# A change to a kernel

A Trainium2 kernel in Tile for eight cores. Each change is traced through the code before it is run; then its result is given, and at the end why.

## The inputs

From the reference program:

~~~python
kernel_name = 'mk_sandwich_d1_jaxref_r4_68d77b'
~~~

The reference program's inputs, by name, type and shape, before any split over the cores:

~~~text
L0_attn_x: bfloat16 [2, 4096, 256]
L0_attn_W_in: bfloat16 [256, 1024]
L0_attn_conv_w: bfloat16 [512, 1, 4]
L0_attn_conv_b: bfloat16 [512]
L0_attn_W_xproj: bfloat16 [512, 48]
L0_attn_W_dt: bfloat16 [16, 512]
L0_attn_b_dt: bfloat16 [512]
L0_attn_A_log: bfloat16 [512, 16]
L0_attn_D_skip: bfloat16 [512]
L0_attn_W_out: bfloat16 [512, 256]
L0_ffn_router: bfloat16 [256, 8]
L0_ffn_experts_gate: bfloat16 [8, 256, 128]
L0_ffn_experts_up: bfloat16 [8, 256, 128]
L0_ffn_experts_down: bfloat16 [8, 128, 256]
L0_ffn_shared_gate: bfloat16 [256, 256]
L0_ffn_shared_up: bfloat16 [256, 256]
L0_ffn_shared_down: bfloat16 [256, 256]
~~~

## The kernel

This version passes the check below. Parts that the changes do not touch are left out, as marked.

~~~python
import numpy as np
import concourse.bass as bass
import concourse.tile as tile
from concourse import mybir
from concourse.masks import make_identity
from concourse.expressions import smax
from collections import defaultdict
from contextlib import ExitStack
BF = mybir.dt.bfloat16
F32 = mybir.dt.float32
ALU = mybir.AluOpType
AF = mybir.ActivationFunctionType
NCH = 4
CH = 1024
TT = 128
EPS = 1e-5
EO = (0, 1, 2, 3, 8, 9, 4, 5, 6, 7)
DAB = 8
TOL = 0.3
DELTA = 0.15
COLS = 3500
WARM = 26
LAT = 0.12
ENG = mybir.EngineType
def input_shard_spec():
    q = ("core_b", "hbm")
    return {
        "L0_attn_W_dt": (None, q),
        "L0_attn_b_dt": (q,),
        "L0_attn_A_log": (q, None),
        "L0_attn_D_skip": (q,),
    }
class Vt:
    def __init__(self, mk, tag=None, bufs=0):
        self.mk, self.tag, self.bufs = mk, tag, bufs
        self.t = mk() if tag is None and mk is not None else None
        self.alloc = tag is None
        self.ops, self.writers = [], []
    def __getitem__(self, k):
        return self.t[k]
class Half:
    def __init__(self, v, b):
        self.v, self.b = v, b
    def __getitem__(self, k):
        return self.v.t[:, self.b][k]
class Op:
    pass
class Sched:
    def __init__(self):
        self.ops = []
    def __call__(self, eng, cost, fn, r=(), w=(), key=0.0, after=(), dma=0.0, lat=0.0):
        o = Op()
# ... lines 53 to 56 left out
        o.fn, o.key, o.dma, o.lat, o.fin, o.users = fn, key, dma, lat, None, []
        r = [v.v if isinstance(v, Half) else v for v in r]
        w = [v.v if isinstance(v, Half) else v for v in w]
        o.vts = list(dict.fromkeys(r + w))
        deps = set(a for a in after if a is not None)
        for v in r:
            deps.update(v.writers)
        for v in o.vts:
            v.ops.append(o)
        for v in w:
            v.writers.append(o)
        deps.discard(o)
        o.deps = deps
        self.ops.append(o)
        return o
    def run(self):
        free, tags = {}, {}
        dmafree = 0.0
        left = list(self.ops)
        for o in left:
            o.nd = len(o.deps)
        for o in left:
            for d in o.deps:
                d.users.append(o)
            if o.prev is not None:
                o.nd += 1
                o.prev.users.append(o)
        ready = [o for o in left if o.nd == 0]
        nleft = len(left)
        def slot(o):
            t = 0.0
            for v in o.vts:
                if not v.alloc:
                    q = tags.setdefault(v.tag, [])
                    if len(q) >= v.bufs:
                        for u in q[len(q) - v.bufs].ops:
                            if u.fin is None:
                                return None
                            t = max(t, u.fin + LAT)
            return t
        pe, started, cur, lock = [], False, None, 0
        while nleft:
            best, cand, crit = {}, [], {}
            for o in ready:
                if o.tset is not None and o.tset != cur or o.settab and lock:
                    continue
                t = slot(o)
# ... lines 104 to 119 left out
            for e, st, o, c in cand:
                if not o.crit and st + c > crit.get(e, 1e9) + TOL:
                    continue
                sc = (o.key, st)
                if st <= emn[e] + DELTA and (e not in best or sc < best[e][0]):
                    best[e] = (sc, st, o, c)
            assert best, [(o.fn, o.key) for o in ready]
# ... lines 127 to 139 left out
            for v in o.vts:
                if not v.alloc:
                    v.alloc = True
                    tags[v.tag].append(v)
                    v.t = v.mk()
            if e == "T":
# ... lines 146 to 151 left out
                else:
                    o.fn()
                pe.append((st + c, o.cols if o.cols is not None else c * 1950))
            elif len(o.alts) > 1:
                o.fn(e)
# ... lines 157 to 167 left out
            for u in o.users:
                u.nd -= 1
                if u.nd == 0:
                    ready.append(u)
        return max(o.fin for o in self.ops)
def kernel(tc, ins, outs):
    nc = tc.nc
    V, G, S, T, Y = nc.vector, nc.gpsimd, nc.scalar, nc.tensor, nc.sync
# ... lines 176 to 180 left out
    xd = [nc.dram_tensor(f"xd{c}", [96, 2, 8, 64], BF) for c in range(NCH)]
    db = nc.dram_tensor("db", [128, 8, 1024], BF)
    od = [nc.dram_tensor(f"od{c}", [8, 128, 512], BF) for c in range(NCH)]
    with ExitStack() as es:
# ... lines 185 to 188 left out
        work = es.enter_context(tc.sbuf_pool(name="work", bufs=2))
# ... lines 190 to 194 left out
        uz2 = [const.tile([128, 8, 256], BF, name=f"uzr{c}") for c in range(2)]
        dg2 = [const.tile([128, 8, 1024], BF, name=f"dgr{c}") for c in range(2)]
        uz_r = [uz2[c % 2] for c in range(NCH)]
        dg_r = [dg2[c % 2] for c in range(NCH)]
        yg_r = [const.tile([128, 8, TT], BF, name=f"ygr{c}") for c in range(NCH)]
        xt = [const.tile([128, 2, 256], BF, name=f"xt{c}") for c in range(NCH)]
        xh = const.tile([48, 256], BF, name="xh")
        hmask = const.tile([48, 1], F32, name="hmask")
        xv = x.rearrange("b (c g t) d -> c g t b d", c=NCH, g=2)
        ENGS = {"V": V, "G": G, "S": S}
        O = Sched()
        NS = 16 * NCH
        BB = (0, 1)
        FG = ((0, 512), (512, 512), (1024, 256))
        def C(mk):
            return Vt(mk)
        def W(shape, dt, name, bufs=2, pool=work, tag=None):
            tag = tag or name
            return Vt(lambda: pool.tile(shape, dt, name=name, tag=tag, bufs=bufs), (pool.name if hasattr(pool, "name") else id(pool), tag), bufs)
        def PG(shape, dt, name):
            return Vt(lambda: psg.tile(shape, dt, name=name, tag="g"), "psg", 2)
        def PD(shape, dt, name):
            return Vt(lambda: psd.tile(shape, dt, name=name, tag="dbu"), "psd", 2)
        def D(q, cost, dma, fn, r=(), w=(), key=0.0, after=()):
            return O(q, cost, fn, r, w, key, after, dma=dma)
        class Mark:
            def __init__(self):
                self.writers, self.ops, self.alloc = [], [], True
        XT = [Mark() for _ in range(NCH)]
        XH, HM = Mark(), Mark()
        def load_x(c, key):
            for g in range(2):
                D("Y", .4, .2, lambda g=g: Y.dma_start(out=xt[c][g * 64:(g + 1) * 64], in_=xv[c, g, bass.ds(pid * 64, 64)]), w=[XT[c]], key=key)
# ... lines 228 to 234 left out
        W_in_sb = C(lambda: work.tile([128, 2, 512], BF, name="W_in_sb", tag="dA", bufs=DAB))
        D("S", .1, .8, lambda: S.dma_start(out=W_in_sb[:], in_=ins["L0_attn_W_in"][:, 0:512].rearrange("(k p) c -> p k c", p=128)), w=[W_in_sb], key=-100)
        cw = C(lambda: work.tile([128, 512, 4], BF, name="cw", tag="dA", bufs=DAB))
        D("G", .5, 1.5, lambda: G.dma_start(out=cw[:], in_=ins["L0_attn_conv_w"].rearrange("c o k -> (o c k)").partition_broadcast(128)), w=[cw], key=-101)
        def ctile(shape, dt, name):
            return C(lambda: const.tile(shape, dt, name=name))
# ... lines 241 to 260 left out
        DBZ = Mark()
        def mkid():
            make_identity(nc, ident[:])
# ... lines 264 to 276 left out
        def load_late(after):
            D("Y", .6, .8, lambda: Y.dma_start(out=Wout[:], in_=ins["L0_attn_W_out"].rearrange("(j p) m -> p j m", p=128)), w=[Wout], key=-1, after=after)
            D("Y", .6, .1, lambda: Y.dma_start(out=Wr[:], in_=ins["L0_ffn_router"].rearrange("(k p) e -> p k e", p=128)), w=[Wr], key=-1, after=after)
            for w, (en, sn) in enumerate((("L0_ffn_experts_gate", "L0_ffn_shared_gate"), ("L0_ffn_experts_up", "L0_ffn_shared_up"))):
                for k in range(2):
                    D("Y", .6, .8, lambda w=w, k=k, en=en: Y.dma_start(out=Wgu[:, w, k, 0:1024].rearrange("p (e f) -> p e f", e=8),
                                                                       in_=ins[en][:, k * 128:(k + 1) * 128, :].rearrange("e p f -> p e f")), w=[Wgu], key=1.5, after=after)
                D("Y", .6, .4, lambda w=w, sn=sn: Y.dma_start(out=Wgu[:, w, :, 1024:1280], in_=ins[sn].rearrange("(k p) f -> p k f", p=128)), w=[Wgu], key=1.5, after=after)
            D("Y", .6, 1.5, lambda: Y.dma_start(out=Wd[:, 0:8, :], in_=ins["L0_ffn_experts_down"].rearrange("e p h -> p e h")), w=[Wd], key=2.5, after=after)
            D("Y", .6, .4, lambda: Y.dma_start(out=Wd[:, 8:10, :], in_=ins["L0_ffn_shared_down"].rearrange("(k p) h -> p k h", p=128)), w=[Wd], key=2.5, after=after)
        for i in range(8):
            w4o = O({"V": .62, "G": 1.15}, 0, lambda e, i=i: ENGS[e].tensor_tensor(W4[:, i // 2, i % 2, :], W_in_sb[:, i % 2, 0:512], cw[:, :, i // 2], ALU.mult),
              r=[W_in_sb, cw], w=[W4], key=-70 + i)
# ... lines 290 to 294 left out
        O("V", .1, lambda: V.tensor_copy(cb32[:], cb16[:]), r=[cb16], w=[cb32], key=-68)
        for k0, s0 in ((0, 32), (32, 0), (64, 0)):
            O("V", .1, lambda k0=k0, s0=s0: V.tensor_copy(Wx96[:, :, k0:k0 + 16], Wx[:, :, s0:s0 + 16]), r=[Wx, Wx96], w=[Wx96], key=-60)
        O("V", .1, lambda: V.tensor_copy(bd32[:], bd16[:]), r=[bd16], w=[bd32], key=-30)
        O("V", .1, lambda: V.tensor_copy(ds32[:], ds16[:]), r=[ds16], w=[ds32], key=-29)
        O("V", .1, lambda: V.tensor_scalar(Ddiag[:], ident[:], ds32[:, 0:1], None, ALU.mult), r=[ds32, ident], w=[Ddiag], key=-28)
        win, blk = defaultdict(list), defaultdict(list)
        expon, blkon = {}, {}
        EXPSET, SILUSET, SPSET = "natural_log_exp_and_others", "silu_and_others", "softplus"
        def tab(name, key, after):
            o = O("S", 1.28, lambda: S.preload_act_table_set(name), key=key, after=after)
            o.settab = name
            return o
        def A(cost, fn, w, **kw):
            hold = w is not None and w != "any"
            o = O("S", cost, fn, after=list(kw.pop("after", ())) + ([expon.get(w)] if hold else []), w=kw.pop("wr", ()), **kw)
            o.tset = EXPSET
            if hold:
                win[w].append(o)
            return o
        def B(cost, fn, w, on, **kw):
            o = O("S", cost, fn, after=list(kw.pop("after", ())) + [on], w=kw.pop("wr", ()), **kw)
            blk[w].append(o)
            return o
        class LN:
            def __init__(self, name, key, w, p=128):
                self.st = W([128, 2, 6], F32, name + "st", tag="lnst", bufs=6)
                self.mv = W([128, 2, 2], F32, name + "mv", tag="lnmv", bufs=6)
                self.rs = W([128, 2, 1], F32, name + "rs", tag="lnrs", bufs=6)
                self.nb = W([128, 2, 1], F32, name + "nb", tag="lnnb", bufs=6)
                self.key, self.w, self.p = key, w, p
            def stats(self, i, src, dep):
                p = self.p
                def f():
                    V.bn_stats(self.st[:p, i, :], src())
                    V.bn_aggr(self.mv[:p, i, :], self.st[:p, i, :])
                O("V", .44, f, r=dep, w=[self.st, self.mv], key=self.key)
            def rstd(self, i0=0, i1=2, nb=True):
                p = self.p
                def f():
                    S.activation(self.rs[:p, i0:i1], self.mv[:p, i0:i1, 1:2], AF.Ln, bias=epst[:p, 0:1])
                    S.activation(self.rs[:p, i0:i1], self.rs[:p, i0:i1], AF.Exp, scale=-0.5)
                if self.w == "G":
                    def pv():
                        G.tensor_tensor(self.rs[:p, i0:i1], self.mv[:p, i0:i1, 1:2], mhalf[:p, i0:i1], ALU.pow)
                    O("V", .07, lambda: V.tensor_scalar(self.mv[:p, i0:i1, 1:2], self.mv[:p, i0:i1, 1:2], EPS, None, ALU.add), r=[self.mv], w=[self.mv], key=self.key + .05)
                    return O("G", .6, pv, r=[self.mv, mhalf], w=[self.rs], key=self.key + .1)
                if self.w is None:
                    def pw():
                        G.tensor_scalar(self.rs[:p, i0:i1], self.mv[:p, i0:i1, 1:2], EPS, None, ALU.add)
                        G.tensor_tensor(self.rs[:p, i0:i1], self.rs[:p, i0:i1], mhalf[:p, i0:i1], ALU.pow)
                    return O("G", 1.0, pw, r=[self.mv, mhalf], w=[self.rs], key=self.key + .1)
                o = A(.5, f, self.w, r=[self.mv, epst], wr=[self.rs], key=self.key + .1)
                if nb:
                    def g():
                        V.scalar_tensor_tensor(self.nb[:, i0:i1], self.mv[:, i0:i1, 0:1], -1.0, self.rs[:, i0:i1], ALU.mult, ALU.mult)
                    O("V", .08, g, r=[self.mv, self.rs], w=[self.nb], key=self.key + .2)
                return o
            def cent(self, i, dst, src, r, w):
                return O("V", .34, lambda: V.tensor_scalar(dst(), src(), self.mv[:self.p, i, 0:1], None, ALU.subtract), r=list(r) + [self.mv], w=w, key=self.key + .2)
            def scale_add(self, i, dst, src, add, r, w, after=()):
                return O("V", .34, lambda: V.scalar_tensor_tensor(dst(), src(), self.rs[:self.p, i, 0:1], add(), ALU.mult, ALU.add), r=list(r) + [self.rs], w=w,
                         key=self.key + .3, after=after)
            def apply(self, engs, i, dst, src, r, w, key=None):
                p = self.p
                def f(e=None):
                    e = e or next(iter(engs))
                    if e == "V":
                        V.tensor_scalar(dst(), src(), self.mv[:p, i, 0:1], self.rs[:p, i, 0:1], ALU.subtract, ALU.mult)
                    elif e == "S":
                        S.activation(dst(), src(), AF.Identity, scale=self.rs[:p, i, 0:1], bias=self.nb[:p, i, 0:1])
                    else:
                        G.tensor_scalar(dst(), src(), self.rs[:p, i, 0:1], self.nb[:p, i, 0:1], ALU.mult, ALU.add)
                rr = list(r) + [self.mv, self.rs]
                if "S" in engs or "G" in engs:
                    rr.append(self.nb)
                return O(engs, 0, f, r=rr, w=w, key=self.key + .3 if key is None else key)
# ... lines 372 to 376 left out
        def send(i, dst, src, **kw):
            return i, dst, cc.remote_dma_broadcast_einops(dst, src, remote_sem=cc.sems[i], **kw)
        def recv(tok, **kw):
            i, dst, inc = tok
            cc.wait_inc(cc.sems[i], inc, acquire=[dst], **kw)
        ST = [dict() for _ in range(NCH)]
        def F_ln(c, k, w):
            st = ST[c]
            l = LN("l1", k, w)
            xn = W([128, 2, 256], BF, "xn")
# ... lines 387 to 392 left out
            def trp():
                for kk in range(2):
                    for b in BB:
                        T.transpose(tp[:, kk, b, :], xn[:, b, kk * 128:(kk + 1) * 128], ident[:])
# ... lines 397 to 400 left out
            O("V", .15, lambda: V.tensor_copy(xnT[:].rearrange("p k b g t -> p (k b) g t")[:, :, :, 0:3],
                                              haloT[:].rearrange("p k (b c g i) -> p (k b) c g i", b=2, c=NCH, g=2)[:, :, c]), r=[haloT], w=[xnT], key=k + .6)
        def F_proj(c, k, w, on):
            st = ST[c]
            us = st["us"] = W([128, 8, 2, 128], BF, "us")
            U, Z = st["U"], st["Z"] = Mark(), Mark()
            xnT = st["xnT"]
            usv = lambda: us[:].rearrange("p (b j) w t -> p j w b t", b=2)
            for i in range(4):
                ww, jj = divmod(i, 2)
                kk = k + i * .3 + (.6 if i >= 2 else 0)
                ps = PG([128, 2, 2, 128], F32, "fps") if not (c == 0 and i < 2) else PD([128, 2, 2, 2, 128], F32, "fpd")
                pv = (lambda ps=ps: ps[:]) if not (c == 0 and i < 2) else (lambda ps=ps: ps[:, 0])
                def mm(pv=pv, ww=ww, jj=jj, j2=0, ns=()):
                    ps = pv()
                    j = jj * 2 + j2
                    if ww == 0:
                        for n in ns:
                            T.matmul(ps[:, j2], W4[:, n // 2, n % 2, j * 128:(j + 1) * 128],
                                     xnT[:, n % 2].rearrange("p b g t -> p (b g) t")[:, :, n // 2:n // 2 + 64],
                                     start=(n == 0), stop=(n == 7))
                    else:
                        for q in range(2):
                            T.matmul(ps[:, j2], Wz[:, q, j * 128:(j + 1) * 128],
                                     xnT[:, q].rearrange("p b g t -> p (b g) t")[:, :, 3:67], start=(q == 0), stop=(q == 1))
# ... lines 426 to 442 left out
        def F_x(c, k):
            st = ST[c]
            us, U = st["us"], st["U"]
            us_ = us
            xp = PG([96, 2, 128], F32, "xp")
            def mx():
                usv = us[:].rearrange("p (b j) w t -> p j w b t", b=2)
                for j in range(4):
                    T.matmul(xp[:], Wx96[:, j, :], usv[:, j, 0], start=(j == 0), stop=(j == 3))
            O("T", .53, mx, r=[U, Wx96], w=[xp], key=k).vts.append(us)
            us.ops.append(O.ops[-1])
            pb = PG([128, 2, 16], F32, "pb")
            def mb():
                for b in BB:
                    for j in range(4):
                        T.matmul(pb[:, b, :], us[:, b * 4 + j, 0, :], Wx[:, j, 16:32], start=(j == 0), stop=(j == 3))
            O("T", .25, mb, r=[U, Wx], w=[pb], key=k + .1).vts.append(us)
            us.ops.append(O.ops[-1])
            xo = W([96, 2, 128], BF, "xo", bufs=1)
            xs = st["xs"] = W([96, 2, 4, 128], BF, "xs", bufs=1)
            bs = W([128, 2, 4, 16], BF, "bs")
            O("S", .4, lambda: S.copy(xo[0:64], xp[0:64]), r=[xp], w=[xo], key=k + .1)
            O("V", .34, lambda: V.tensor_tensor(xo[64:96], xp[64:96], xo[32:64], ALU.subtract), r=[xp, xo], w=[xo], key=k + .3)
            O("V", .36, lambda: V.tensor_copy(xs[:], xo[:].unsqueeze(2).to_broadcast([96, 2, 4, 128])), r=[xo], w=[xs], key=k + .35)
            O("S", .3, lambda: S.copy(bs[:], pb[:].unsqueeze(2).to_broadcast([128, 2, 4, 16])), r=[pb], w=[bs], key=k + .2)
            DB = st["DB"] = Mark()
            prev = ST[c - 1]["sd"] if c else None
            DBH = st["DBH"] = [Mark(), Mark()]
            for nh in range(2):
# ... lines 472 to 476 left out
        def F_send(c, k, gate, dgate=()):
            st = ST[c]
            XD, UZ, DG = st["XD"], st["UZ"], st["DG"] = Mark(), Mark(), [Mark(), Mark()]
            xs, us = st["xs"], st["us"]
# ... lines 481 to 490 left out
                da.append(O("G", .1, lambda: G.tensor_copy(dchk[:], dts[:, 0:1]), r=[dts], w=[dchk], key=k + .2))
# ... lines 492 to 502 left out
        def D_sp(c, k, w, on):
            st = ST[c]
            dl = st["delta"] = W([128, CH], F32, "delta")
            v = W([128, 8, 128], BF, "v", bufs=1)
            for hf in range(2):
                sl = slice(hf * 512, hf * 512 + 512)
                dp = PG([128, 512], F32, "dp")
                O("T", .27, lambda dp=dp, sl=sl: T.matmul(dp[:], Wdt[:], st["dts"][:, sl], start=True, stop=True), r=[st["dts"], Wdt], w=[dp], key=k, after=[on])
                B(.62, lambda dp=dp, sl=sl: S.activation(dl[:, sl], dp[:], AF.Softplus, bias=bd32[:, 0:1]), w, on, r=[dp, bd32], wr=[dl], key=k + .1)
                O({"V": .62} if c == 0 else {"G": 1.1}, 0,
                  lambda e="V" if c == 0 else "G", sl=sl, hf=hf: ENGS[e].tensor_tensor(v[:, :, hf * 64:hf * 64 + 64], dl[:, sl].rearrange("p (r t) -> p r t", r=8),
                                                              uz_r[c][:, :, hf * 64:hf * 64 + 64], ALU.mult), r=[dl, st["UZ"]], w=[v], key=k + 1)
            vp = PG([128, 8, 128], BF, "vp")
            def tr():
                for r in range(8):
                    T.transpose(vp[:, r, :], v[:, r, :], ident[:])
# ... lines 519 to 521 left out
        EXPO, CT, DA, DP, HP, HC, YA, HL = {}, {}, {}, {}, {}, {}, {}, {}
        HM_, CL, EX = {}, [None], [None]
        def E_chunk(c, n0, n1, w):
            dl = ST[c]["delta"]
            for n in range(n0, n1):
                dA = DA[16 * c + n] = W([128, CH], F32, "dA", bufs=DAB)
                A(1.06, lambda dA=dA, n=n: S.activation(dA[:], dl[:], AF.Exp, scale=Aneg[:, n:n + 1]), w, r=[dl, Aneg], wr=[dA], key=16 * c + n - 12)
                O.ops[-1].prev, EX[0] = EX[0], O.ops[-1]
        def S_chunk(c):
            st = ST[c]
            vT = st["vT"]
            yp = st["yp"] = Vt(lambda: psy.tile([128, 2, 512], F32, name="yp", tag="yp"), "yp", 1)
            hl = HL[c] = W([128, 16], BF, "hls")
            hm = HM_[c] = [Mark() for _ in range(8)]
            def dskip():
                for hf in BB:
                    T.matmul(yp[:, hf, :], Ddiag[:], uz_r[c][:, :, hf * 64:hf * 64 + 64], start=True, stop=False)
            YA = []
            ya = O("T", .53, dskip, r=[st["UZ"], Ddiag], w=[yp], key=16 * c + 1)
            for n in range(16):
                s = 16 * c + n
                if n % 2 == 0:
                    ct = CT[s // 2] = W([128, 2, CH], BF, "Cbc", bufs=3, pool=big)
                    if s == 0:
                        O("G", .1, lambda ct=ct: G.memset(ct[:, 0, 0:2], 0.0), w=[ct], key=-20, after=[ST[0]["sd"]])
                    cl = D("Y", .4, 1.6, lambda ct=ct, n=n: Y.dma_start(out=ct[:], in_=xd[c][n:n + 2].rearrange("n g r t -> n (g r t)").partition_broadcast(128)),
                      r=[st["XD"], ct], w=[ct], key=s - 3.5, after=[ST[0]["sd"]] if c == 0 else [])
                    cl.prev, CL[0] = CL[0], cl
                    h = HP[s // 2] = W([128, 2, CH], BF, "h", bufs=3, pool=big)
                dA = DA[s]
                dp = PD([128, 2, 512], F32, "dbu")
                def fill(nd=0, dp=dp, n=n):
                    for m in range(nd):
                        T.matmul(dp[:, 0, :], ident[:], zt[:, 0:512], start=True, stop=True)
                    dgv = dg_r[c][:].rearrange("p r (h t n) -> p r h n t", h=2, n=8)
                    for r in range(8):
                        for g in range(2):
                            T.matmul(dp[:, g, r * 64:r * 64 + 64], vT[g * 64:g * 64 + 64, r, :],
                                     dgv[g * 64:g * 64 + 64, r, n // 8, n % 8, :], start=True, stop=True)
# ... lines 561 to 563 left out
                O("V", 2.24, lambda h=h, dA=dA, dp=dp, n=n: V.tensor_tensor_scan(
                    h[:, n % 2, :], dA[:], dp[:].rearrange("p g f -> p (g f)"), 0.0 if c == 0 else hlp[:, n:n + 1], ALU.mult, ALU.add),
                  r=[dA, dp] + ([HM_[c - 1][n // 2]] if hlp else []), w=[h], key=s)
                if hlp:
                    O.ops[-1].vts.append(hlp)
                    hlp.ops.append(O.ops[-1])
                hc = W([128, CH], BF, "hc", bufs=3)
                if s == NS - 1:
                    for g in BB:
                        ho = O("V", .34, lambda g=g, hc=hc, h=h, ct=ct, n=n: V.tensor_tensor(hc[:, g * 512:(g + 1) * 512], h[:, n % 2, g * 512:(g + 1) * 512],
                                                                                      ct[:, n % 2, g * 512:(g + 1) * 512], ALU.mult), r=[h, ct], key=-100)
# ... lines 575 to 579 left out
                O({"G": 2.1, "V": .62}, 0, lambda e, hc=hc, h=h, ct=ct, n=n: ENGS[e].tensor_tensor(hc[:], h[:, n % 2, :], ct[:, n % 2, :], ALU.mult),
                  r=[h, ct], w=[hc], key=s + .1 if s < NS - 2 else -100).pen = {"V": 0.0 if s >= NS - 2 else 5.0}
                if n % 2 and c < NCH - 1:
                    O("S", .12, lambda h=h, n=n: S.copy(hl[:, n - 1:n + 1], h[:, :, CH - 1]), r=[h], w=[hm[n // 2]], key=s - 30)
                    O.ops[-1].vts.append(hl)
                    hl.ops.append(O.ops[-1])
                def yacc(hc=hc, n=n):
                    for hf in BB:
                        T.matmul(yp[:, hf, :], ident[:], hc[:, hf * 512:(hf + 1) * 512], start=False, stop=(n == 15))
# ... lines 589 to 591 left out
            for g in BB:
                O("V", .62, lambda g=g: V.tensor_tensor(yg[:, :, g * 64:g * 64 + 64], yp[:, g].rearrange("p (r t) -> p r t", r=8),
                                                   uz_r[c][:, :, 128 + g * 64:192 + g * 64], ALU.mult), r=[st["UZ"]] + ([] if YA else [yp]), w=[yg], key=k, after=YA[g:g + 1])
                st.setdefault("ygo", []).append(O.ops[-1])
                if YA:
                    O.ops[-1].vts.append(yp)
            YS, YR = Mark(), Mark()
            st["YR"] = YR
            def sy():
                st["ytok"] = send(5 * c + 2, yg_r[c][:], yg[:], rearrange="R p S t -> S p R t")
# ... lines 602 to 604 left out
        def P_a(c, k, w):
            st = ST[c]
            tail = c == NCH - 1
            op = (PD if tail else PG)([128, 2, 256], F32, "op")
            def mo(b):
                for q in range(4):
                    T.matmul(op[:, b, :], yg_r[c][:, b * 4 + q, :], Wout[:, q, :], start=(q == 0), stop=(q == 3))
            if tail:
                x1 = st["x1"] = W([128, 2, 256], F32, "x1")
                xn2 = W([128, 2, 256], BF, "xn2", bufs=1)
                xc = W([128, 2, 256], F32, "xc", bufs=1)
                MO, X1, XN = ([Mark(), Mark()] for _ in range(3))
                st["XN"] = XN
                l2 = [LN("l2", k + b, w) for b in BB]
                l3 = [LN("l3", k + b + 2, w) for b in BB]
                for b in BB:
                    O("T", .53, lambda b=b: mo(b), r=[st["YR"], Wout], w=[MO[b]], key=k).vts.append(op)
                    op.ops.append(O.ops[-1])
                for b in BB:
                    l2[b].stats(b, lambda b=b: op[:, b, :], [MO[b]])
                    op.ops.append(O.ops[-1])
                    l2[b].rstd(b, b + 1, nb=False)
                    oc = l2[b].cent(b, lambda b=b: xc[:, b, :], lambda b=b: op[:, b, :], [MO[b]], [])
                    oc.vts.append(xc)
                    op.ops.append(oc)
                    oa = l2[b].scale_add(b, lambda b=b: x1[:, b, :], lambda b=b: xc[:, b, :], lambda b=b: xt[c][:, b, :], [XT[c]], [X1[b]], after=[oc])
                    oa.vts += [xc, x1]
                    l2r1 = oa
                    x1.writers.append(oa)
                    l3[b].stats(b, lambda b=b: x1[:, b, :], [X1[b]])
                    st["l3r", b] = l3[b].rstd(b, b + 1, nb=False)
                    l3[b].apply({"V": .34}, b, lambda b=b: xn2[:, b, :], lambda b=b: x1[:, b, :], [X1[b]], [XN[b]]).vts.append(xn2)
                st["xn2"] = xn2
                dummy([l2r1], 8, k + 1)
                return
            for b in BB:
                O("T", .53, lambda b=b: mo(b), r=[st["YR"], Wout], w=[op], key=k)
                O.ops[-1].tset, O.ops[-1].lock = EXPSET, 1
            l2 = LN("l2", k + .5, w)
            for b in BB:
                l2.stats(b, lambda b=b: op[:, b, :], [op])
            st["l2r"] = l2.rstd(nb=True)
            st["l2r"].lock = -2
            x1 = st["x1"] = W([128, 2, 256], F32, "x1")
            for b in BB:
                l2.apply({"S": .5}, b, lambda b=b: x1[:, b, :], lambda b=b: op[:, b, :], [op], [x1])
            for b in BB:
                O("G", .65, lambda b=b: G.tensor_tensor(x1[:, b, :], x1[:, b, :], xt[c][:, b, :], ALU.add), r=[x1, XT[c]], w=[x1], key=k + 1)
            l3 = LN("l3", k + 1.5, w)
            xn2 = W([128, 2, 256], BF, "xn2", bufs=1)
            for b in BB:
                l3.stats(b, lambda b=b: x1[:, b, :], [x1])
            l3.rstd(nb=True)
            for b in BB:
                l3.apply({"S": .5}, b, lambda b=b: xn2[:, b, :], lambda b=b: x1[:, b, :], [x1], [xn2])
            st["xn2"] = xn2
        def dummy(after, n, key):
            yp = ST[NCH - 1]["yp"]
            def f():
                for _ in range(n):
                    T.matmul(yp[:, 0, :], ident[:], zt[:, 0:512], start=True, stop=True)
            o = O("T", .27 * n, f, r=[ident, zt], key=key, after=list(after) + ST[NCH - 1]["ygo"])
            yp.ops.append(o)
        def P_b(c, k, w):
            st = ST[c]
            xn2 = st["xn2"]
            tail = c == NCH - 1
            XM = st["XM"] = [Mark(), Mark()]
            xT = st["xT"] = W([128, 2, 2, 128], BF, "xT", bufs=1)
            tp = PG([128, 2, 2, 128], BF, "tp2")
            for bs in ((0,), (1,)) if tail else (BB,):
                def tr(bs=bs):
                    for q in range(2):
                        for b in bs:
                            T.transpose(tp[:, q, b, :], xn2[:, b, q * 128:(q + 1) * 128], ident[:])
                tro = O("T", .17 * len(bs), tr, r=[st["XN"][bs[0]]] if tail else [xn2], w=[tp], key=k + 2)
                if tail:
                    tro.vts.append(xn2)
                    if bs[0]:
                        dummy([tro], 2, k + 2)
                    tpo = O("V", .2, lambda b=bs[0]: V.tensor_copy(xT[:, :, b, :], tp[:, :, b, :]), w=[xT, XM[bs[0]]], key=k + 2.1, after=[tro])
                    tpo.vts.append(tp)
                    tp.ops.append(tpo)
                else:
                    O("S", .62, lambda: S.copy(xT[:], tp[:]), r=[tp], w=[xT], key=k + 2.1)
            if tail:
                lg = PG([128, 2, 8], F32, "lg")
                m8, sh = W([128, 2, 8], F32, "m8"), W([128, 2, 8], F32, "sh", bufs=1)
                lgs, ex, sm = W([128, 2, 8], F32, "lgs"), W([128, 2, 8], F32, "ex"), W([128, 2], F32, "sm")
                rc, co = W([128, 2], F32, "rc"), W([128, 2, 8], F32, "co")
                st["co"] = co
                CO = st["CO"] = [Mark(), Mark()]
                SHM, EXM = [Mark(), Mark()], [Mark(), Mark()]
                for b in BB:
                    def ml(b=b):
                        for q in range(2):
                            T.matmul(lg[:, b, :], xT[:, q, b, :], Wr[:, q, :], start=(q == 0), stop=(q == 1))
                    mo_ = O("T", .13, ml, r=[XM[b], Wr], w=[lg], key=k + 2.2)
                    def rt(b=b):
                        V.tensor_copy(lgs[:, b, :], lg[:, b, :])
                        V.max(m8[:, b, :], lgs[:, b, :])
                        V.tensor_scalar(sh[:, b, :], lgs[:, b, :], m8[:, b, 0:1], None, ALU.subtract)
                    ro = O("V", .3, rt, w=[SHM[b]], key=k + 2.3, after=[mo_])
                    ro.vts += [lg, lgs, m8, sh]
                    lg.ops.append(ro)
                    po = O("G", 1.5, lambda b=b: G.tensor_tensor(ex[:, b, :], efull[:, b, :], sh[:, b, :], ALU.pow), r=[efull, SHM[b]], w=[EXM[b]], key=k + 2.4)
                    po.vts += [ex, sh]
                for b in BB:
                    def rco(b=b):
                        V.tensor_reduce(sm[:, b:b + 1], ex[:, b, :], mybir.AxisListType.X, ALU.add)
                        V.reciprocal(rc[:, b:b + 1], sm[:, b:b + 1])
                        V.scalar_tensor_tensor(co[:, b, :], lgs[:, b, :], m8[:, b, 1:2], ex[:, b, :], ALU.is_ge, ALU.mult)
                        V.tensor_scalar(co[:, b, :], co[:, b, :], rc[:, b:b + 1], None, ALU.mult)
                    O("V", .4, rco, r=[EXM[b]], w=[CO[b], co], key=k + 2.6).vts += [sm, rc, ex]
                return
            lg = PG([128, 2, 8], F32, "lg")
            def ml():
                for b in BB:
                    for q in range(2):
                        T.matmul(lg[:, b, :], xT[:, q, b, :], Wr[:, q, :], start=(q == 0), stop=(q == 1))
            O("T", .25, ml, r=[xT, Wr], w=[lg], key=k + 2.2)
            m8, nm = W([128, 2, 8], F32, "m8"), W([128, 2], F32, "nm")
            lgs, ex, sm = W([128, 2, 8], F32, "lgs"), W([128, 2, 8], F32, "ex"), W([128, 2], F32, "sm")
            rc, co = W([128, 2], F32, "rc"), W([128, 2, 8], F32, "co")
            st["co"] = co
            def rt():
                V.tensor_copy(lgs[:], lg[:])
                for b in BB:
                    V.max(m8[:, b, :], lgs[:, b, :])
                V.tensor_scalar(nm[:].unsqueeze(2), m8[:, :, 0:1], -1.0, None, ALU.mult)
            O("V", .4, rt, r=[lg], w=[lgs, m8, nm], key=k + 2.3)
            def rx():
                for b in BB:
                    S.activation(ex[:, b, :], lgs[:, b, :], AF.Exp, bias=nm[:, b:b + 1], accum_out=sm[:, b:b + 1])
            st["rx"] = A(.6, rx, w, r=[lgs, nm], wr=[ex, sm], key=k + 2.4)
            def rco():
                V.reciprocal(rc[:], sm[:])
                for b in BB:
                    V.scalar_tensor_tensor(co[:, b, :], lgs[:, b, :], m8[:, b, 1:2], ex[:, b, :], ALU.is_ge, ALU.mult)
                for b in BB:
                    V.tensor_scalar(co[:, b, :], co[:, b, :], rc[:, b:b + 1], None, ALU.mult)
            O("V", .45, rco, r=[ex, sm, lgs, m8], w=[co, rc], key=k + 2.6)
        def P_gate(c, k, w, on):
            st = ST[c]
            xT = st["xT"]
            tail = c == NCH - 1
            for b in BB:
                st["sg", b] = W([128, 1280], BF, "sg")
            for fi in range(3):
                f0, fn = FG[fi]
                if tail:
                    gp = PD([128, 2, 512], F32, "gpt") if fi < 2 else PG([128, 2, 256], F32, "gpu")
                for b in BB:
                    if not tail:
                        gp = PG([128, 512], F32, "gp")
                    sg = st["sg", b]
                    gv = (lambda gp=gp, b=b, fn=fn: gp[:, b, 0:fn]) if tail else (lambda gp=gp, fn=fn: gp[:, 0:fn])
                    kk = k + .2 * (b * 3 + fi)
                    def mg(gv=gv, b=b, f0=f0, fn=fn):
                        for q in range(2):
                            T.matmul(gv(), xT[:, q, b, :], Wgu[:, 0, q, f0:f0 + fn], start=(q == 0), stop=(q == 1))
                    O("T", .53 * fn / 512, mg, r=[st["XM"][b] if tail else xT, Wgu], w=[gp], key=kk, after=[] if tail else [on])
                    B(.2 + .43 * fn / 512, lambda gv=gv, sg=sg, f0=f0, fn=fn: S.activation(sg[:, f0:f0 + fn], gv(), AF.Silu), w, on, r=[gp], wr=[sg], key=kk + .1)
        def P_up(c, k, kb=1.0):
            st = ST[c]
            tail = c == NCH - 1
            xT, co = st["xT"], st["co"]
            for b in BB:
                sg = st["sg", b]
                ups = []
                kk = k + b * kb
                for fi in range(3):
                    f0, fn = FG[fi]
                    if not tail:
                        up = PG([128, 512], F32, "up")
                    elif fi < 2:
                        if b == 0:
                            st["ut", fi] = PD([128, 2, 512], F32, "upt") if fi else Vt(lambda: psy.tile([128, 2, 512], F32, name="ypu", tag="yp"), "yp", 1)
                        up = Half(st["ut", fi], b)
                    else:
                        if b == 0:
                            st["ut", fi] = PG([128, 2, 256], F32, "upu")
                        up = Half(st["ut", fi], b)
                    ups.append(up)
                    def mu(up=up, b=b, f0=f0, fn=fn):
                        for q in range(2):
                            T.matmul(up[:, 0:fn], xT[:, q, b, :], Wgu[:, 1, q, f0:f0 + fn], start=(q == 0), stop=(q == 1))
                    O("T", .53 * fn / 512, mu, r=[st["XM"][b], Wgu] if tail else [xT, Wgu, co, sg], w=[up], key=kk + .2 * fi)
                uc = W([128, 512], BF, "ffu", bufs=2)
                H = st["H", b] = [Mark(), Mark(), Mark()]
                def stt(sg=sg, up=ups[0], b=b, h=0):
                    for e in range(4 * h, 4 * h + 4):
                        V.scalar_tensor_tensor(sg[:, e * 128:(e + 1) * 128], sg[:, e * 128:(e + 1) * 128], co[:, b, e:e + 1],
                                               up[:, (e - 4 * h) * 128:(e - 4 * h + 1) * 128], ALU.mult, ALU.mult)
                def ucp(up=ups[1], b=b, uc=uc):
                    for e in range(4):
                        S.activation(uc[:, e * 128:(e + 1) * 128], up[:, e * 128:(e + 1) * 128], AF.Copy, scale=co[:, b, 4 + e:5 + e])
                cm = [st["CO"][b]] if tail else [co]
                O("V", 1.04, stt, r=[ups[0], sg] + cm, w=[H[0]], key=kk + .1)
                O("S", 1.6, ucp, r=[ups[1]] + cm, w=[uc], key=kk + .3)
                O("V", .35, lambda sg=sg, uc=uc: V.tensor_tensor(sg[:, 512:1024], sg[:, 512:1024], uc[:], ALU.mult), r=[sg, uc], w=[H[1]], key=kk + .6)
                O("V", .35, lambda sg=sg, up=ups[2]: V.tensor_tensor(sg[:, 1024:1280], sg[:, 1024:1280], up[:, 0:256], ALU.mult), r=[sg, ups[2]], w=[H[2]], key=kk + .5)
        def P_dn(c, k, kb=1.0):
            st = ST[c]
            tail = c == NCH - 1
            ff = st["ff"] = W([128, 2, 256], F32, "ff", bufs=1)
            for b in BB:
                sg, H = st["sg", b], st["H", b]
                kk = k + b * kb
                hT = W([128, 10, 128], BF, "hT", bufs=2)
                hpt = PD([128, 2, 8, 128], BF, "hpt") if tail else None
                for e0, e1 in ((0, 6), (6, 10)):
                    hp = hpt if tail else PG([128, 6, 128], BF, "hp")
                    hv = (lambda hp=hp, q=e0 // 6: hp[:, q]) if tail else (lambda hp=hp: hp[:])
                    def th(hv=hv, sg=sg, e0=e0, e1=e1):
                        for e in range(e0, e1):
                            T.transpose(hv()[:, e - e0, :], sg[:, EO[e] * 128:(EO[e] + 1) * 128], ident[:])
                    tho = O("T", .067 * (e1 - e0), th, r=[sg] + ([H[0], H[2]] if e0 == 0 else [H[1]]), w=[hp], key=kk + .1 * (e0 != 0))
                    ce = "V" if tail and e0 == 0 else "S"
                    cp = O(ce, .2 + .106 * (e1 - e0) if ce == "S" else .47,
                           lambda f=S.copy if ce == "S" else V.tensor_copy, hT=hT, hv=hv, e0=e0, e1=e1: f(hT[:, e0:e1, :], hv()[:, 0:e1 - e0, :]),
                           r=[] if tail else [hp], w=[hT], key=kk + .2, after=[tho])
                    if tail:
                        cp.vts.append(hp)
                        hp.ops.append(cp)
                fo = PG([128, 256], F32, "fo")
                pm = []
                for e0 in (0, 5):
                    def dn(fo=fo, hT=hT, e0=e0):
                        for e in range(e0, e0 + 5):
                            T.matmul(fo[:], hT[:, e, :], Wd[:, EO[e], :], start=(e == 0), stop=(e == 9))
                    pm = [O("T", .67, dn, r=[hT, Wd], w=[fo], key=kk + .4, after=pm)]
                st["fo", b] = fo
                if not tail:
                    O("S", .4, lambda fo=fo, b=b: S.copy(ff[:, b, :], fo[:]), r=[fo], w=[ff], key=kk + .6)
        def P_fin(c, k, w):
            st = ST[c]
            tail = c == NCH - 1
            ff, x1 = st["ff"], st["x1"]
            l4 = LN("l4", k, w)
            src = (lambda b: st["fo", b][:]) if tail else (lambda b: ff[:, b, :])
            dep = (lambda b: st["fo", b]) if tail else (lambda b: ff)
            if not tail:
                for b in BB:
                    l4.stats(b, lambda b=b: src(b), [dep(b)])
                st["l4r"] = l4.rstd(nb=True)
            ob = W([128, 2, 256], BF, "ob")
            OD = Mark()
            for b in BB:
                if tail:
                    l4 = LN("l4", k + b, "G")
                    l4.stats(b, lambda b=b: src(b), [dep(b)])
                    l4.rstd(b, b + 1, nb=False)
                    oc = l4.cent(b, lambda b=b: ff[:, b, :], lambda b=b: src(b), [dep(b)], [])
                    oc.vts.append(ff)
                    oa = l4.scale_add(b, lambda b=b: ob[:, b, :], lambda b=b: ff[:, b, :], lambda b=b: x1[:, b, :], [x1], [], after=[oc])
                    oa.vts += [ff, ob]
                else:
                    oa = l4.apply({"S": .5}, b, lambda b=b: ff[:, b, :], lambda b=b: src(b), [dep(b)], [])
                    late = c == NCH - 2
                    O("V" if late else "G", .34 if late else .65, lambda b=b, e=V if late else G: e.tensor_tensor(ob[:, b, :], ff[:, b, :], x1[:, b, :], ALU.add), r=[ff, x1], w=[ob], key=k + 1, after=[oa])
                if tail:
                    OD = Mark()
                    so = dg2[0][:, :, b * 256:(b + 1) * 256]
                    D("G", .1, 1.5, lambda b=b, so=so: recv(send(18 if b == 0 else 20, so, ob[:, b, :], repeat="R p f -> S p R f")), w=[OD], key=k + 2, after=[oa]).lat = 1
                    O.ops[-1].vts.append(ob)
                    for g in BB:
                        D("Y", .4, .8, lambda b=b, g=g, so=so: Y.dma_start(
                            out=out[b, c * CH + g * 512:c * CH + (g + 1) * 512, :].rearrange("(r t) d -> t r d", r=8),
                            in_=so[g * 64:g * 64 + 64]), r=[OD], key=k + 3)
            if c in (NCH - 3, NCH - 2):
                so = dg2[0][:, :, 512:1024] if c == NCH - 2 else dg2[1][:, :, 0:512]
                D("G", .1, 3.0, lambda: recv(send(5 * c + 3, so, ob[:].rearrange("p b d -> p (b d)"), repeat="R p f -> S p R f")), r=[ob], w=[OD], key=k + 2,
                  after=[ST[NCH - 1]["yw"]]).lat = 1
                for b in BB:
                    for g in BB:
                        D("Y", .4, .8, lambda b=b, g=g: Y.dma_start(
                            out=out[b, c * CH + g * 512:c * CH + (g + 1) * 512, :].rearrange("(r t) d -> t r d", r=8),
                            in_=so[g * 64:g * 64 + 64, :, b * 256:(b + 1) * 256]), r=[OD], key=k + 3)
            elif not tail:
                D("G", .1, 2.9, lambda: recv(send(5 * c + 3, od[c][:], ob[:].rearrange("p b d -> p (b d)"), repeat="R p f -> S R p f")), r=[ob], w=[OD], key=k + 2,
                  after=[ST[NCH - 1]["sy"]] if c >= 1 else []).lat = 1
                for b in BB:
                    for g in range(2):
                        D("Y", .55, 1.6, lambda b=b, g=g: Y.dma_start(out=out[b, c * CH + g * 512:c * CH + (g + 1) * 512, :].rearrange("(r t) d -> r t d", r=8),
                                                                 in_=od[c][:, g * 64:g * 64 + 64, b * 256:(b + 1) * 256]), r=[OD], key=k + 3)
        for i in range(WARM):
            wt = PD([128, 2, 512], F32, "wt")
            def warm(wt=wt):
                for q in range(2):
                    T.matmul(wt[:, q, :], ident[:], zt[:, 0:512], start=True, stop=True)
            O("T", .86 if i < 5 else .52, warm, r=[ident, zt], w=[wt], key=-5).warm = True
        PW, PB = "p", "p"
        eon = tab(EXPSET, -110, [])
        expon[PW] = eon
        lh = LN("lh", -79, PW, p=48)
        lh.stats(0, lambda: xh[:, :], [XH])
        lh.rstd(0, 1, nb=False)
        O("V", .1, lambda: V.tensor_tensor(lh.rs[:48, 0], lh.rs[:48, 0], hmask[:, 0:1], ALU.mult), r=[lh.rs, HM], w=[lh.rs], key=-78.8)
        xnh = ctile([48, 256], BF, "xnh")
        lh.apply({"V": .3}, 0, lambda: xnh[:], lambda: xh[:], [XH], [xnh])
        hps = PG([128, 2, 48], BF, "hps")
        def trh():
            for k in range(2):
                T.transpose(hps[:, k, :], xnh[:, k * 128:(k + 1) * 128], ident[0:48, 0:48])
        O("T", .2, trh, r=[xnh, ident], w=[hps], key=-78.5)
        O("V", .2, lambda: V.tensor_copy(haloT[:], hps[:]), r=[hps], w=[haloT], key=-78.4)
        F_ln(0, -80, PW)
        F_ln(1, -60, None)
        A(.2, lambda: S.activation(Aneg[:], al16[:], AF.Exp), PW, r=[al16], wr=[Aneg], key=-45)
        O("V", .1, lambda: V.tensor_scalar(Aneg[:], Aneg[:], -1.0, None, ALU.mult), r=[Aneg], w=[Aneg], key=-10)
        siluon = tab(SILUSET, -66, list(win[PW]))
        F_proj(0, -65, PB, siluon)
        F_x(0, -64.3)
        F_send(0, -60, ())
        F_proj(1, -40, PB, siluon)
        spon = tab(SPSET, -36, list(blk[PB]))
        D_sp(0, -35, PB, spon)
        expon[0] = tab(EXPSET, -4, list(blk[PB]))
        F_x(1, -30)
        load_late([ST[0]["sd"]])
        load_x(2, 1.2)
        load_x(3, 1.3)
        for c in range(NCH):
            k0 = 16 * c
            E_chunk(c, 0, 16, "any")
            S_chunk(c)
            q0 = k0 - 8
            if c >= 1:
                P_a(c - 1, q0 - 14, "any")
            if c >= 2:
                P_up(c - 2, q0 - 2)
                P_dn(c - 2, q0)
                P_fin(c - 2, q0 + 4, "any")
            if c + 1 < NCH:
                F_send(c + 1, q0 + (5 if c else 0), [ST[c - 1]["yw"]] if c else [])
            if c + 2 < NCH:
                F_ln(c + 2, q0 + 3, "any")
            if c + 1 < NCH:
                sp = tab(SPSET, k0 + 12, ST[c + 1]["dts"].writers + (ST[c + 2]["xnT"].writers if c + 2 < NCH else []))
                D_sp(c + 1, q0 + 10, c, sp)
                if c + 2 < NCH:
                    sl = tab(SILUSET, q0 + 10, list(blk[c]))
                    F_proj(c + 2, q0 + 11, c, sl)
                expa = tab(EXPSET, q0, list(blk[c]))
                if c + 2 < NCH:
                    F_x(c + 2, q0 + 13)
            if c >= 1:
                P_b(c - 1, q0 - 14, "any")
                sl = tab(SILUSET, k0 + 12, [ST[c - 1]["rx"]] + ([expa] if c + 1 < NCH else []))
                P_gate(c - 1, q0 + 11.5, (c, "g"), sl)
                tab(EXPSET, q0, list(blk[c, "g"]))
        a, z = NCH - 2, NCH - 1
        k0 = NS
        P_up(a, k0 - 2)
        P_dn(a, -96)
        P_fin(a, -95, "any")
        P_a(z, -90, "any")
        sl = tab(SILUSET, k0 + 6, [ST[a]["l4r"], ST[z]["l3r", 0], ST[z]["l3r", 1]])
        P_b(z, -85, NCH)
        P_gate(z, -80, NCH, sl)
        P_up(z, -79)
        P_dn(z, -78)
        P_fin(z, -76, "any")
        O.run()
~~~

## The check

Each version is built for the chip and then run in the instruction-level simulator with its race detector on. The run must end, and the outputs must be finite and agree with the reference within bounds. A version can fail by a data race, a semaphore race, a deadlock, NaN or inf, wrong values, a read of memory that it has not written, or a refusal by the build. The simulator fills memory that was never written with NaN and refuses most reads of bytes that still belong to an earlier tile. Tile gives a tile its slot at its first write; tiles of one tag take their slots in the order in which the code first writes them, while other ready work may be reordered; a deadlock over slots is found when the kernel is built.

## Change 1, to the kernel above

~~~diff
--- before.py
+++ after.py
@@ -844,25 +844,25 @@
             l4 = LN("l4", k, w)
             src = (lambda b: st["fo", b][:]) if tail else (lambda b: ff[:, b, :])
             dep = (lambda b: st["fo", b]) if tail else (lambda b: ff)
-            if not tail:
+            late = c >= NCH - 2
+            if not late:
                 for b in BB:
                     l4.stats(b, lambda b=b: src(b), [dep(b)])
                 st["l4r"] = l4.rstd(nb=True)
             ob = W([128, 2, 256], BF, "ob")
             OD = Mark()
             for b in BB:
-                if tail:
+                if late:
                     l4 = LN("l4", k + b, "G")
                     l4.stats(b, lambda b=b: src(b), [dep(b)])
                     l4.rstd(b, b + 1, nb=False)
                     oc = l4.cent(b, lambda b=b: ff[:, b, :], lambda b=b: src(b), [dep(b)], [])
                     oc.vts.append(ff)
-                    oa = l4.scale_add(b, lambda b=b: ob[:, b, :], lambda b=b: ff[:, b, :], lambda b=b: x1[:, b, :], [x1], [], after=[oc])
+                    oa = l4.scale_add(b, lambda b=b: ob[:, b, :], lambda b=b: ff[:, b, :], lambda b=b: x1[:, b, :], [x1], [] if tail else [ob], after=[oc])
                     oa.vts += [ff, ob]
                 else:
                     oa = l4.apply({"S": .5}, b, lambda b=b: ff[:, b, :], lambda b=b: src(b), [dep(b)], [])
-                    late = c == NCH - 2
-                    O("V" if late else "G", .34 if late else .65, lambda b=b, e=V if late else G: e.tensor_tensor(ob[:, b, :], ff[:, b, :], x1[:, b, :], ALU.add), r=[ff, x1], w=[ob], key=k + 1, after=[oa])
+                    O("G", .65, lambda b=b: G.tensor_tensor(ob[:, b, :], ff[:, b, :], x1[:, b, :], ALU.add), r=[ff, x1], w=[ob], key=k + 1, after=[oa])
                 if tail:
                     OD = Mark()
                     so = dg2[0][:, :, b * 256:(b + 1) * 256]
@@ -957,10 +957,10 @@
         a, z = NCH - 2, NCH - 1
         k0 = NS
         P_up(a, k0 - 2)
-        P_dn(a, -96)
-        P_fin(a, -95, "any")
+        P_dn(a, -50)
+        P_fin(a, -50, "any")
         P_a(z, -90, "any")
-        sl = tab(SILUSET, k0 + 6, [ST[a]["l4r"], ST[z]["l3r", 0], ST[z]["l3r", 1]])
+        sl = tab(SILUSET, k0 + 6, [ST[z]["l3r", 0], ST[z]["l3r", 1]])
         P_b(z, -85, NCH)
         P_gate(z, -80, NCH, sl)
         P_up(z, -79)
~~~

### Trace

1. The hunks. P_fin hunk: `late = c >= NCH - 2` now selects the statistics, normalisation and output path. Chunk 2 leaves the joint `l4` with `rstd(nb=True)` on S and takes the per-half path with `LN("l4", k + b, "G")`. Touched: tags lnst, lnmv, lnrs and lnnb (bufs 6), `ff` (bufs 1), `ob` (bufs 2), and the key `st["l4r"]`. `scale_add` gets `[ob]` as its write list for chunk 2. The old add of x1 stays on G, for chunks 0 and 1 only. Tail hunk: `P_dn(a, -50)`, `P_fin(a, -50, "any")`, and `ST[a]["l4r"]` leaves the dependencies of the last Silu table load.

2. Names. For c = 2, `st["l4r"]` is no longer set. Its printed reader for `a` was the `sl = tab(SILUSET, k0 + 6, ...)` line, which drops it. `ST[z]["l3r", 0]` and `[..., 1]` are still set in the tail branch of P_a. For c = 0 and 1, `late` is false, so the joint path is whole. In the final branch, `c in (NCH - 3, NCH - 2)` uses `so`, `ob` and `OD`, all defined there for c = 2.

3. Arithmetic of chunk 2, b = 0. `stats(0)` reads `ff[:, 0, :]` after both `S.copy(ff[:, b, :], fo[:])` operations, since `ff.writers` holds both. `rstd(0, 1, nb=False)` with w == "G" adds EPS on V to `mv[:, 0:1, 1:2]`, then G raises to `mhalf`, giving the reciprocal root. `cent` computes `ff - mean` in place from `mv[:, 0, 0:1]`, which the EPS addition leaves alone. `scale_add` then does `ff * rs + x1`. That equals the old Identity activation with scale rs and bias nb plus x1. For b = 1 a second LN is made; `stats(1)` reads `ff[:, 1, :]`, which `cent(0)` never writes. The closures bind b by default arguments and the LN by `self`, so rebinding `l4` is harmless.

4. Operand legality. `ff`, `x1`, `mv`, `rs` and `ob` are all SBUF work tiles on 128 partitions, so both tensor inputs of the `scalar_tensor_tensor` start in the same quadrant. G's pow touches only `mv`, `mhalf` and `rs`; the Trainium skill bars GPSIMD from PSUM, and none of these is there. `mhalf` is made in left-out lines, but is read in the same slices by the tail, and also by the w-None path of F_ln(1).

5. Does the send see both halves of `ob`? `D("G", .1, 3.0, ..., r=[ob], w=[OD])` depends on `ob.writers`. With `[] if tail else [ob]`, each chunk 2 `oa` joins that list, so both halves precede the send. `oa.vts += [ff, ob]` lists `ob` twice; the allocation loop sets `v.alloc = True` at the first, so `mk` runs once. The semaphore index is still 13, against 18 and 20 for the tail, and the destination `dg2[0][:, :, 512:1024]` is disjoint from the tail's columns 0:512.

6. Is `ff` protected against reuse? It has one buffer. `slot` asks that every operation in the previous tile's `.ops` be finished. For chunk 2 these are the two copies, two stats and two cents (through `r`). The `oa` operations read `ff`, but `oa.vts += [ff, ob]` does not append to `ff.ops`; the old add had `r=[ff, x1]` and did. So the slot test lets the tail's `ff` be made once chunk 2's cents are done, even if a chunk 2 `oa` has not been emitted. That is a real gap in the record. It bites only if the tail's first `cent`, key -75.8, is emitted before chunk 2's `oa`, keys -49.7 and -48.7.

7. Can that order arise? The tail's `cent` needs the tail's `fo`, hence its whole chain: yg exchange, P_a, P_b, P_gate, P_up, P_dn. The tail's gate writes tag `sg`, which has two buffers, both held by chunk 2 until its transposes `th` are finished. After those, chunk 2 needs hT copies, two down groups of about 1.3 µs, a copy, stats and a pow of .6 µs. The tail after its first `sg` write needs six Silu pieces, the up products, two S copies of 1.6, transposes and its own downs and statistics. The chosen start is bounded by `st <= emn[e] + DELTA`, so higher-priority work delays key -50 work only when it is ready nearly at once. The gap probably stays shut, with several microseconds of margin, but no printed line forces it.

8. Could the last Silu load strand an operation with `tset` EXPSET? Previously `l4r` of chunk 2 ordered that load. Chunk 2's fin now uses no exponential: G pow and V only. Chunk 3's exponentials precede `l3r` of z through scan, yp, yg and P_a. Chunk 1's `l4r` has key about 44.1, and formerly was ordered through the single `ff`. Now chunk 1's down must still free `sg` before chunk 2's gate, leaving only its fin loose. That fin is mid-scan work, and z's `l3r` comes after the exchange. Stranding is improbable.

9. Order of table loads: chunk 2's gate Silu load waits only on `rx` of chunk 2, with key 60; the following EXPSET load waits on `blk[3, "g"]`. If the gate load is emitted first, z's `l3r`, with tset EXPSET, cannot run until the EXPSET load, so the final Silu load follows it. The bad order needs z's `l3r` before the gate load, which is ready well before the final exchange; the key-51 exponentials are the last competition on S. Parts of `run` that choose tables are left out.

10. Slots in the LN tags: chunk 2 now takes two tiles of each of lnst, lnmv and lnrs. Stats, EPS addition, pow, cent and scale_add are listed through `r` or `w`, so a seventh tile waits for the first's readers. Each needs only earlier emitted work, and the chunk 2 and z chains do not wait on each other's tiles in a ring. PSUM "g" tiles likewise: chunk 2's `hp` is freed by an S copy with no table condition, and `fo` by `S.copy` into `ff`, whose slot waits only on chunk 1.

11. Weighing. Values, names and operands hold. The riskiest new access is chunk 2's `oa` reading `ff`, unlisted in `ff.ops`; the two-buffer `sg` tag and the tail's long dependency chain make it come first in practice. After that rank the loosened table order, where failure would be an assertion at build. None of these is certain on the printed lines, and the estimated order favours the right one. The forecast is a pass, with the schedule as the remaining risk.

Verdict before the run: it passes the check (chance of passing: 75 in 100).

### Result

The version deadlocked.

~~~text
concourse.bass_interp.DeadlockException: Deadlock detected!
Tile ff_3407 (needed by I-3408, InstTensorScalarPtr from kernel.py::354) is waiting for a slot of tag 'ff' (without tag= or offset=, a tile's tag is its name) of pool 'work' (bufs=1); all of that tag's slots are held by ff_3150.
If the tiles on a line above must be live at the same time, raise bufs= for their tag or give some of them another tag.
Core 0, ins I-3412, InstTensorScalarPtr from kernel.py::356 deadlocked waiting for instruction I-3408, InstTensorScalarPtr from kernel.py::354 to complete in instruction I-3412
Core 0, ins I-3418, InstTensorScalarPtr from kernel.py::356 deadlocked waiting for instruction I-3412, InstTensorScalarPtr from kernel.py::356 to start in instruction I-3418
Core 0, ins I-3419, InstRemoteDMABroadcastHostgenTriggerAnt from kernel.py::378 deadlocked waiting for instruction I-3412, InstTensorScalarPtr from kernel.py::356 to complete in instruction I-3419
Core 0, ins I-3420, InstRemoteWaitInc from kernel.py::381 deadlocked waiting for instruction I-3419, InstRemoteDMABroadcastHostgenTriggerAnt from kernel.py::378 to complete in instruction I-3420
Core 0, ins I-3421, InstRemoteDMABroadcastHostgenTriggerAnt from kernel.py::378 deadlocked waiting for instruction I-3418, InstTensorScalarPtr from kernel.py::356 to complete in instruction I-3421
Core 0, ins I-3421, InstRemoteDMABroadcastHostgenTriggerAnt from kernel.py::378 deadlocked waiting for instruction I-3420, InstRemoteWaitInc from kernel.py::381 to start in instruction I-3421
Core 0, ins I-3422, InstRemoteWaitInc from kernel.py::381 deadlocked waiting for instruction I-3421, InstRemoteDMABroadcastHostgenTriggerAnt from kernel.py::378 to complete in instruction I-3422
Core 0, ins I-3425, InstBNStats from kernel.py::329 deadlocked waiting for instruction I-3418, InstTensorScalarPtr from kernel.py::356 to start in instruction I-3425
[cut]
~~~

## Trying a fix

Step 6 found this gap. ff_3407, wanted by I-3408 (cent, line 354), is the tail's; ff_3150 is chunk 2's. I-3418, likely chunk 2's second oa, queues behind I-3412 (line 356). The repair is to record oa in ff.ops, where slot looks. The message is cut.

~~~diff
--- before.py
+++ after.py
@@ -861,4 +861,5 @@
                     oa = l4.scale_add(b, lambda b=b: ob[:, b, :], lambda b=b: ff[:, b, :], lambda b=b: x1[:, b, :], [x1], [] if tail else [ob], after=[oc])
                     oa.vts += [ff, ob]
+                    ff.ops.append(oa)
                 else:
                     oa = l4.apply({"S": .5}, b, lambda b=b: ff[:, b, :], lambda b=b: src(b), [dep(b)], [])
~~~

With both chunk 2 oa operations in ff.ops, slot returns None for the tail's first cent until they are emitted, so the last readers of the old ff precede the new one. They need only chunk 2's rs, x1 and an ob slot, none of which waits on the tail's cent. No tile is added, so space is unchanged. The remaining risk is a changed emission order, including the table loads of steps 8 and 9, or a hidden fault. Chance of passing: 85 in 100.

The patched version passed the check.

The run confirms that recording `oa` in `ff.ops` removes the deadlock; the patched version was not run on a chip, and the run did not show the emission order. The patch cures the fault for the check. It gives up the emission of the tail's first `cent` ahead of chunk 2's `oa`. Passing `[x1, ff]` as the read list of `scale_add` would record the same read. The forecast's "They need only chunk 2's rs, x1 and an ob slot" leaves out the `cent` in `after=[oc]`.

## Why change 1 failed

The deciding rule comes from the code and the message: under `tc.manual_schedule`, where each engine keeps the written order, a reader of the old tile that shares an engine queue with the first write of a new tile that needs its slot must be emitted before that write. Otherwise the read that frees the slot waits behind the write that needs it. Formerly chunk 2's final add had `r=[ff, x1]`, which put it in the recorded list, and the tail's tile was the last of its tag, so the missing entry for the tail's own `oa` did no harm.

On a chip. The build stops while the instructions are being ordered, so no program exists and nothing reaches a chip.

The trace in hindsight. Step 6 found the gap: "if a chunk 2 `oa` has not been emitted". Step 7 then dismissed it: "The gap probably stays shut, with several microseconds of margin, but no printed line forces it". It added up costs as if chunk 2's chain ran unhindered. After the `th` transposes free `sg`, chunk 2's downs, copies, stats, cents and `oa` carry keys near -50, while the tail's, from its router on, carry about -83 to -74. `sc = (o.key, st)` lets the tail win on each engine whenever both are within `DELTA`, so the margin is not kept. Step 7 also charged the tail with two S copies of 1.6, although its first `cent` depends only on the b = 0 copy; and the first `sg` buffer is freed by chunk 2's b = 0 transposes alone, while the statistics before each chunk 2 `oa` need the downs of both halves. The printed keys and `slot` showed that nothing compels the order.

Step 10's "do not wait on each other's tiles in a ring" holds at most for the tags it examined; the ring ran through `ff` and the V queue. Step 11 ranked the gap as the riskiest access, yet named only the table order as leading to failure, omitting the slot deadlock.

To carry over. When a change gives a tile a new reader in a hand scheduler that guards reuse by a recorded list, check that this reader enters the list. If it does not, treat a lower priority for the old tile's work (here a larger key) as able to put the first write of the tile that takes over its slot ahead of it, whatever a latency estimate says.
